# Causal attention between two half-weighted feed-forward layers with packed quantised weights

A Trainium2 kernel in raw Bass, and a series of changes to it. Each change is traced through the code, then its result is given.

The program runs six phases one after another: weight unpacking, a feed-forward, the q, k and v projections, attention, the output projection and a second feed-forward. The attention phase walks 32 groups, each a 512-query tile of one pair of heads, in 160 steps of two key blocks. For each group the tensor engine computes score chunks and the vector engine takes their row maxima. Those maxima are split into three bf16 parts on gpsimd, transposed, and sent by DMA into rows `KR` to `KR + 2` of `q_st`, where rows of -1.0 in `k_st` subtract them inside the score matmul. Python schedules (`chunk_at`, `turn_at`, `free_at`) fix where each engine's program places maxima, turns and loads, and counting semaphores order the engines.

## The inputs

The reference program's inputs, by name, type and shape:

~~~text
L0_attn_h: float32 [1, 2048, 256]
L0_attn_Wq: float32 [256, 256]
L0_attn_bq: float32 [256]
L0_attn_Wk: float32 [256, 256]
L0_attn_bk: float32 [256]
L0_attn_Wv: float32 [256, 256]
L0_attn_bv: float32 [256]
L0_attn_Wo: float32 [256, 256]
L0_attn_bo: float32 [256]
L0_ffn_gate_W_packed: int32 [2048, 128]
L0_ffn_gate_scales: float32 [2048, 8]
L0_ffn_up_W_packed: int32 [2048, 128]
L0_ffn_up_scales: float32 [2048, 8]
L0_ffn_down_W_packed: int32 [256, 1024]
L0_ffn_down_scales: float32 [256, 64]
~~~

## The kernel

This version passes the check below. Parts that the changes do not touch are left out, as marked.

~~~python
from contextlib import ExitStack
import concourse.bass as bass
from concourse import mybir
F32 = mybir.dt.float32
F32R = mybir.dt.float32r
BF16 = mybir.dt.bfloat16
I32 = mybir.dt.int32
U8 = mybir.dt.uint8
U16 = mybir.dt.uint16
F16 = mybir.dt.float16
ALU = mybir.AluOpType
ACT = mybir.ActivationFunctionType
AX = mybir.AxisListType
P = 128
T, H, F = 2048, 256, 2048
NH = 16
HD = H // NH
EPS = 1e-5
TT = T // P
BT = 512
NB = T // BT
SUB = BT // P
PL = 2
NQ = F // P
GT = 4
NG = NQ // GT
BLK = 16
PASSES = ((0, 0), (0, 1), (1, 0))
MASKED = -1e30
CREDIT = 2
START = -3e38
NPAIR = NH // 2
HALF = 64
NPART = 3
Q_PARTS = (0, 0, 0, 1, 1, 2)
K_PARTS = (0, 1, 2, 0, 1, 0)
NKB = T // P
KR = len(Q_PARTS) * HD
QSLOTS = 4
KSLOTS = 12
LOADS = 13
SBANKS = 3
MBANKS = 3
PRING = 8
VW = 34
def build_program(nc, h, Wq, bq, Wk, bk, Wv, bv, Wo, bo, gW, gS, uW, uS, dW, dS, out):
    nc.disable_value_cache = True
    outer = ExitStack()
    def tensors(stack, phase):
        return lambda name, shape, dt: stack.enter_context(nc.sbuf_tensor(f"{phase}_{name}", shape, dt))
    with outer:
# ... lines 52 to 63 left out
        psum = outer.enter_context(nc.psum_tensor("psum", [P, 8, BT], F32))
        qk_dram = nc.dram_tensor("qk_parts", (2 * NPART, H, T), BF16, kind="Internal").ap()
        v_dram = nc.dram_tensor("v_rows", (NPAIR, P, NKB, 2 * HD), F32, kind="Internal").ap()
        def as_f32(ap):
            return ap.bitcast(F32)
        def norm_stats(b):
            for i in range(SUB):
                t = b * SUB + i
                last = nc.vector.bn_stats(stats[:, bass.ds(t, 1), :].rearrange("p o c -> p (o c)"),
                                          x[:, bass.ds(t, 1), :].rearrange("p o c -> p (o c)"))
            return last
# ... lines 75 to 83 left out
        def norm_block(dve, s, b, use, xb):
            dve.wait_ge(s["turned"], use + 1)
            for i in range(SUB):
                t = b * SUB + i
                last = nc.vector.tensor_scalar(xb[:, i, :], x[:, bass.ds(t, 1), :].rearrange("p o c -> p (o c)"),
                                               mean_var[:, bass.ds(t, 1), 0], rstd[:, bass.ds(t, 1)],
                                               ALU.subtract, ALU.mult)
            last.then_inc(s["xb"], 1)
        def norm_scalar(act, s):
            act.wait_ge(s["var"], 1)
            nc.scalar.activation(deviation[:, :], var_eps[:, :], ACT.Sqrt).then_inc(s["std"], 1)
        def turn_tensor(xb, bank):
            for pl in range(PL):
                for i in range(SUB):
                    last = nc.tensor.transpose(psum[:, bank + pl, i * P:(i + 1) * P],
                                               xb[:, i, pl::PL], ident[:, :])
            return last
        def dequantise(s):
            with ExitStack() as st:
# ... lines 103 to 113 left out
                NGR = 3 * NG
                def rows(w):
                    return w.rearrange("(c p two) j -> p c two j", p=P, two=2)
                with nc.Block() as block:
# ... lines 118 to 135 left out
                    @block.gpsimd
                    def _(pool):
                        nc.gpsimd.memset(ident[:, :], 0.0).then_inc(s["ident"], 1)
                        pool.wait_ge(s["ident"], 1)
                        nc.gpsimd.affine_select(out=ident[:, :], in_=ident[:, :], compare_op=ALU.not_equal, fill=1.0,
                                                base=0, pattern=[[-1, P]], channel_multiplier=1).then_inc(s["ident"], 1)
                        pool.wait_ge(s["ident"], 2)
                        nc.gpsimd.tensor_copy(identb[:, :], ident[:, :]).then_inc(s["ident"], 1)
                    @block.scalar
                    def _(act):
# ... lines 146 to 159 left out
                        for n in range(NGR + 1):
                            if n < NGR:
                                act.wait_ge(s[f"codes{n}"], 16 if n % 3 < 2 else 32)
                                if n >= 2:
                                    act.wait_ge(s["turned_c"], n - 1)
# ... lines 165 to 199 left out
                        def low_part(n):
                            dve.wait_ge(s["w_hi"], n + 1)
                            nc.vector.tensor_tensor(w_lo[:, n], weight[:, n % 2], as_f32(w_hi[:, n]), ALU.subtract).then_inc(s["w_lo"], 1)
# ... lines 203 to 224 left out
        def ffn(phase, s, store):
            with ExitStack() as st:
# ... lines 227 to 231 left out
                ACC = 6
                SPLIT = NQ // 2
                def loop(engine, block_steps):
                    with engine.Fori(0, NB // 2) as it:
                        block_steps(it * 2, 0, it * 2 + 1)
                        block_steps(it * 2 + 1, 1, it * -2 + 2)
                with nc.Block() as block:
                    @block.tensor
                    def _(pe):
                        def turn(use):
                            pe.wait_ge(s["xb"], use + 1)
                            if not isinstance(use, int):
                                pe.wait_ge(s["xt_lo"], use)
                            turn_tensor(xb, 4).then_inc(s["turned"], 1)
# ... lines 246 to 288 left out
                        def split(use, k):
                            act.wait_ge(s["turned"], use + 2)
                            nc.scalar.activation(xt[:, k, 0, :, :], psum[:, 4:6, :], ACT.Copy).then_inc(s["xt_hi"], 1)
                        def high_part(b, q):
                            u = q % 2
                            n = b * NQ + q
                            act.wait_ge(s["product"], n + 1 + CREDIT)
                            act.wait_ge(s["down"], n + 1)
                            nc.scalar.activation(inner[:, 0, u, :], act_out[:, u, :], ACT.Copy).then_inc(s["inner_hi"], 1)
# ... lines 298 to 320 left out
                        def split(use, k):
                            dve.wait_ge(s["xt_hi"], use + 1)
                            nc.vector.tensor_tensor(xt[:, k, 1, :, :], psum[:, 4:6, :], as_f32(xt[:, k, 0, :, :]),
                                                    ALU.subtract).then_inc(s["xt_lo"], 1)
                        def low_part(b, q):
                            u = q % 2
                            dve.wait_ge(s["inner_hi"], b * NQ + q + 1)
                            nc.vector.tensor_tensor(inner[:, 1, u, :], act_out[:, u, :], as_f32(inner[:, 0, u, :]),
                                                    ALU.subtract).then_inc(s["inner_lo"], 1)
                        def add(b):
                            dve.wait_ge(s["down"], (b + 1) * NQ + CREDIT)
                            for j in range(2):
                                dst = x[:, bass.ds(b * SUB + 2 * j, 2), :].rearrange("p a c -> p (a c)")
                                last = nc.vector.scalar_tensor_tensor(dst, psum[:, ACC + j, :], 0.5, dst, ALU.mult, ALU.add)
                            last.then_inc(s["added"], 1)
                            if not store:
                                dve.wait_ge(s["added"], b + 2)
# ... lines 338 to 364 left out
                    @block.gpsimd
                    def _(pool):
                        pool.sem_inc(s["down"], CREDIT)
                        pool.sem_inc(s["turned"], 1)
                    @block.sync
                    def _(sp):
                        if store:
                            with nc.sync.Fori(0, NB) as b:
                                sp.wait_ge(s["added"], b + 2)
                                sp.dma_start(out[0, bass.ds(b * BT, BT), :].rearrange("(t p) c -> p t c", p=P),
                                             x[:, bass.ds(b * SUB, SUB), :]).then_inc(s["stored"], 16)
                            sp.wait_ge(s["stored"], 16 * NB)
        def qkv(s):
            with ExitStack() as st:
# ... lines 379 to 386 left out
                NU = 4
# ... lines 388 to 392 left out
                SCALE = HD ** -0.5
                def loop(engine, block_steps):
                    with engine.Fori(0, NB // 2) as it:
                        block_steps(it * 2, 0, it * 2 + 1)
                        block_steps(it * 2 + 1, 1, it * -2 + 2)
                with nc.Block() as block:
                    @block.sync
                    def _(sp):
                        for m, w in enumerate((Wq, Wk, Wv)):
                            sp.dma_start(raw[:, m, :, :], w.rearrange("(hh p) c -> p hh c", p=P)).then_inc(s["loaded"], 16)
                        for m, b_ in enumerate((bq, bk)):
                            sp.dma_start(bias[:, m, :], b_.rearrange("(hh p) -> p hh", p=P),
                                         allow_slow_non_contiguous=True).then_inc(s["loaded"], 16)
                        sp.dma_start(bias_v[:, :], bv.rearrange("(o c) -> o c", o=1).broadcast_to([P, H])).then_inc(s["loaded"], 16)
                        def block_steps(b, k, following):
                            for u in range(NU):
# ... lines 409 to 421 left out
                    def _(pe):
                        def turn(use):
                            pe.wait_ge(s["xb"], use + 1)
                            if not isinstance(use, int):
                                pe.wait_ge(s["xt_lo"], use)
                            turn_tensor(xb, 4).then_inc(s["turned"], 1)
# ... lines 428 to 451 left out
                        turn(0)
                        pe.wait_ge(s["loaded"], 96)
                        for m in range(3):
                            if m == 2:
# ... lines 456 to 464 left out
                    def _(act):
                        def split(use, k):
                            act.wait_ge(s["turned"], use + 2)
                            nc.scalar.activation(xt[:, k, 0, :, :], psum[:, 4:6, :], ACT.Copy).then_inc(s["xt_hi"], 1)
# ... lines 469 to 477 left out
                        def block_steps(b, k, following):
                            for u in range(NU):
# ... lines 480 to 482 left out
                                nc.scalar.activation(full[:, u, :], psum[:, u, :], ACT.Identity,
                                                     scale=SCALE if kind == 0 else 1.0,
                                                     bias=bias_q[:, half:half + 1] if kind == 0 else bias[:, 1, half:half + 1]
                                                     ).then_inc(s["full"], 1)
                                part(b, u, 0)
# ... lines 488 to 493 left out
                        split(0, 0)
                        act.wait_ge(s["loaded"], 96)
                        nc.scalar.activation(bias_q[:, :], bias[:, 0, :], ACT.Copy, scale=SCALE).then_inc(s["bias_q"], 1)
                        for m in range(3):
# ... lines 498 to 503 left out
                    def _(dve):
                        def split(use, k):
                            dve.wait_ge(s["xt_hi"], use + 1)
                            nc.vector.tensor_tensor(xt[:, k, 1, :, :], psum[:, 4:6, :], as_f32(xt[:, k, 0, :, :]),
                                                    ALU.subtract).then_inc(s["xt_lo"], 1)
                        def lesser(b, u, j):
                            n = b * NU + u
                            dve.wait_ge(s[f"part_{j + 1}"], n + 1)
                            if j == 0:
                                nc.vector.tensor_tensor(rest[:, u, :], full[:, u, :], parts[:, u, 0, :], ALU.subtract).then_inc(s["rest"], 1)
                            else:
                                nc.vector.tensor_tensor(parts[:, u, 2, :], rest[:, u, :], parts[:, u, 1, :], ALU.subtract).then_inc(s["part_3"], 1)
                        def block_steps(b, k, following):
# ... lines 517 to 539 left out
                        loop(nc.vector, block_steps)
                    @block.gpsimd
                    def _(pool):
                        pool.sem_inc(s["turned"], 1)
                        for u in range(NU):
                            pool.sem_inc(s[f"part_out{u}"], 16)
                            pool.sem_inc(s[f"v_out{u}"], 16)
        def attention(s):
            groups = [(qt, p) for half in range(2) for p in range(NPAIR) for qt in (2 * half, 2 * half + 1)]
            NG_A = len(groups)
            steps = [(g, kb) for g, (qt, _) in enumerate(groups) for kb in range(0, SUB * (qt + 1), 2)]
            NS = len(steps)
            begin = [next(d for d, e in enumerate(steps) if e[0] == g) for g in range(NG_A)] + [NS]
            NL = NG_A // 2
            def places():
                first, before, owner, at = [], [], [None] * KSLOTS, 0
                for n in range(NL):
                    size = groups[2 * n + 1][0] + 1
                    if at + size > KSLOTS:
                        at = 0
                    first.append(at)
                    old = [owner[k] for k in range(at, at + size)] + [n - QSLOTS]
                    before.append(max(o for o in old if o is not None))
                    for k in range(at, at + size):
                        owner[k] = n
                    at += size
                return first, before
            slot, before = places()
            def free_at(n):
                return begin[2 * before[n] + 2] + 1 if before[n] >= 0 else (-1, -1, 0, 3)[n]
            chunks = [(g, i, c) for g, (qt, _) in enumerate(groups) for i in range(SUB) for c in range(qt + 1)]
            LEAD = 4
            def chunk_steps():
                room = [3 if d < 8 or 34 <= d < 48 else 2 for d in range(NS)]
                at, d = [], NS - 1
                for g, _, _ in reversed(chunks):
                    loaded = free_at(g // 2) + 6 if g >= 4 else -1
                    d = min(d, begin[g] - 1 - LEAD)
                    while d > loaded and not room[d]:
                        d -= 1
                    d = max(d, loaded)
                    if d >= 0:
                        room[d] -= 1
                    at.append(max(d, -1))
                return at[::-1]
            chunk_at = chunk_steps()
            ends = [max(e for e, c in enumerate(chunks) if c[0] == g) for g in range(NG_A)]
            turn_at = [-1] + [chunk_at[ends[g]] + 2 if chunk_at[ends[g]] >= 0 else 0 for g in range(1, NG_A)]
            def turned(d):
                return [g for g in range(NG_A) if turn_at[g] == d]
            def maxima_behind(d, j):
                mine = [(e, hd) for e, a in enumerate(chunk_at) if a == d for hd in range(2)]
                return mine[len(mine) * CUTS[j] // 10:len(mine) * CUTS[j + 1] // 10]
            CUTS = (0, 3, 5, 8, 10)
            def ended(d):
                return steps[d][0] if d == NS - 1 or steps[d + 1][0] != steps[d][0] else None
            def gathered(d):
                return ended(d - 2) if 2 <= d < NS else None
            def x_numbers():
                n, turns, gathers = 0, {}, {}
# ... lines 600 to 606 left out
                gathers[NG_A - 1] = n
                return turns, gathers
            turn_use, gather_use = x_numbers()
            S0, M0, O0, X0 = 0, 3, 6, 7
            def first_query(qt, kb):
                at = max(0, P * (kb - SUB * qt))
                return 0 if (qt, kb) == (0, 1) else at
            masks = [(d, j) for d, (g, kb) in enumerate(steps) if kb >= SUB * groups[g][0] for j in range(4)]
            with ExitStack() as st:
                tb = tensors(st, "attn")
                q_st = tb("q_st", [P, 2, QSLOTS, 2 * BT], BF16)
                k_st = tb("k_st", [P, 2, KSLOTS, BT], BF16)
                prob = tb("prob", [P, PRING, BT], F32)
                vals = tb("vals", [P, KSLOTS * SUB, VW], F32)
                o_sb = tb("o_sb", [P, 2, BT], F32)
                pick = tb("pick", [P, VW], F32)
# ... lines 623 to 632 left out
                with nc.Block() as block:
                    @block.sync
                    def _(sp):
                        def load(n, j):
                            qt, p = groups[2 * n]
                            b, k0, keys = n % QSLOTS, slot[n], (qt + 2) * BT
                            hd, j = divmod(j, 6)
                            rows = slice(p * 2 * HD + hd * HD, p * 2 * HD + (hd + 1) * HD)
                            if hd == 2:
                                sp.dma_start(vals[:, k0 * SUB:(k0 + qt + 2) * SUB, 1:1 + 2 * HD], v_dram[p, :, 0:SUB * (qt + 2), :]
                                             ).then_inc(s[f"stack{b}"], 16)
                            elif j < 3:
                                j, n, part = ((0, 3, 0), (3, 2, 1), (5, 1, 2))[j]
                                sp.dma_start(q_st[j * HD:(j + n) * HD, hd, b, :], qk_dram[part, rows, qt * BT:keys].unsqueeze(0).broadcast_to(
                                                 [n, HD, 2 * BT])).then_inc(s[f"stack{b}"], 16)
                            else:
                                j, n = ((0, 3), (3, 2), (5, 1))[j - 3]
                                sp.dma_start(k_st[j * HD:(j + n) * HD, hd, k0:k0 + qt + 2, :].rearrange("p c t -> p (c t)"),
                                             qk_dram[NPART:NPART + n, rows, 0:keys]).then_inc(s[f"stack{b}"], 16)
                        def max_row(g):
                            sp.wait_ge(s["max_rows"], g + 1)
                            b, o = g // 2 % QSLOTS, g % 2 * BT
                            for hd in range(2):
                                sp.dma_start(q_st[KR:KR + NPART, hd, b, o:o + BT], max_rows[NPART * SUB * hd:NPART * SUB * (hd + 1), g % 2, :]
                                             ).then_inc(s[f"max_in{g % 4}"], 16)
                        for n in range(2):
                            for j in range(LOADS):
                                load(n, j)
                        for d in range(-1, NS):
                            for g in turned(d):
                                max_row(g)
                            for n in range(2, NL):
                                for j in range(LOADS):
                                    if free_at(n) + j // 3 == d:
                                        if j == 0 and before[n] >= 0:
                                            sp.wait_ge(s["weighted"], begin[2 * before[n] + 2])
                                        load(n, j)
                    @block.gpsimd
                    def _(pool):
                        nc.gpsimd.tensor_copy(identb[:, :], ident[:, :]).then_inc(s["made"], 1)
                        nc.gpsimd.memset(mask[:, :], 0.0).then_inc(s["made"], 1)
                        pool.wait_ge(s["made"], 2)
                        nc.gpsimd.affine_select(out=mask[:, BT - P:BT], in_=mask[:, BT - P:BT], compare_op=ALU.is_ge, fill=MASKED,
                                                base=0, pattern=[[-1, P]], channel_multiplier=1).then_inc(s["made"], 1)
                        pool.wait_ge(s["made"], 3)
                        nc.gpsimd.memset(pick[:, :], 0.0).then_inc(s["made"], 1)
                        n = 4
                        for hd, (first, den) in enumerate(((1, 0), (HD - 1, 2 * HD - 1))):
                            for k in range(2):
                                row = 32 * (2 * hd + k)
                                for cols, r in ((pick[:, hd * HD:(hd + 1) * HD], row + first), (pick[:, 2 * HD + hd:2 * HD + hd + 1], row + den)):
                                    pool.wait_ge(s["made"], n)
                                    nc.gpsimd.affine_select(out=cols, in_=cols, compare_op=ALU.not_equal, fill=1.0, base=-r,
                                                            pattern=[[-1, cols.shape[1]]], channel_multiplier=1).then_inc(s["made"], 1)
                                    n += 1
                        nc.gpsimd.memset(vals[:, :, 0:1], 1.0).then_inc(s["made"], 1)
                        nc.gpsimd.memset(vals[:, :, VW - 1:VW], 1.0).then_inc(s["made"], 1)
                        def split_max(g):
                            pool.wait_ge(s["row_max"], g + 1)
                            if g >= 2:
                                pool.wait_ge(s["x_full"], turn_use[g - 2] + 1)
                            if g >= 1:
                                pool.wait_ge(s["max_parts"], g)
                            nc.gpsimd.tensor_copy(max_parts[:, g % 2, :, 0, :], row_max[:, g % 2]).then_inc(s["max_step"], 1)
                            pool.wait_ge(s["max_step"], 3 * g + 1)
                            nc.gpsimd.tensor_tensor(max_rest[:, :, :], row_max[:, g % 2], max_parts[:, g % 2, :, 0, :],
                                                    ALU.subtract).then_inc(s["max_step"], 1)
                            pool.wait_ge(s["max_step"], 3 * g + 2)
                            nc.gpsimd.tensor_copy(max_parts[:, g % 2, :, 1, :], max_rest[:, :, :]).then_inc(s["max_step"], 1)
                            pool.wait_ge(s["max_step"], 3 * g + 3)
                            nc.gpsimd.tensor_tensor(max_parts[:, g % 2, :, 2, :], max_rest[:, :, :], max_parts[:, g % 2, :, 1, :],
                                                    ALU.subtract).then_inc(s["max_parts"], 1)
                        def mask_prob(d, j):
                            g, kb = steps[d]
                            qt = groups[g][0]
                            kb += j // 2
                            at = first_query(qt, kb)
                            wide = 2 * P if (qt, kb) == (0, 1) else P
                            t = prob[:, (4 * d + j) % PRING, at:at + wide]
                            pool.wait_ge(s["exp"], 4 * d + j + 1)
                            nc.gpsimd.affine_select(out=t, in_=t, compare_op=ALU.is_ge, fill=0.0, base=P - wide,
                                                    pattern=[[1, wide]], channel_multiplier=-1).then_inc(s["masked"], 1)
                        for d in range(-1, NS):
                            for g in range(NG_A):
                                if chunk_at[ends[g]] == d:
                                    split_max(g)
                            for j in range(4):
                                if (d, j) in masks:
                                    mask_prob(d, j)
                    @block.tensor
                    def _(pe):
                        def score(d, j):
                            g, kb = steps[d]
                            qt, b, k0 = groups[g][0], g // 2 % QSLOTS, slot[g // 2]
                            k, hd = divmod(j, 2)
                            at = first_query(qt, kb + k)
                            n = 4 * d + j
                            if kb == 0 and j == 0:
                                pe.wait_ge(s[f"max_in{g % 4}"], 32 * (g // 4 + 1))
                                if g == 2:
                                    pe.wait_ge(s["late_ones"], 1)
                            if n >= SBANKS:
                                pe.wait_ge(s["exp"], n - SBANKS + 1)
                            rows = slice(0, KR + NPART)
                            c, o = divmod(kb + k, SUB)
                            nc.tensor.matmul(psum[:, S0 + n % SBANKS, at:BT], k_st[rows, hd, k0 + c, o * P:(o + 1) * P],
                                             q_st[rows, hd, b, g % 2 * BT + at:g % 2 * BT + BT], start=True, stop=True).then_inc(s["scored"], 1)
                        def maxima(e, hd):
                            g, i, c = chunks[e]
                            qt, b, k0 = groups[g][0], g // 2 % QSLOTS, slot[g // 2]
                            if i == 0 and c == 0 and hd == 0:
                                pe.wait_ge(s[f"stack{b}"], LOADS * 16 * (g // 2 // QSLOTS + 1))
                            n = 2 * e + hd
                            if n >= MBANKS:
                                pe.wait_ge(s["max_read"], n - MBANKS + 1)
                            cols = BT if c < qt else P * (i + 1)
                            nc.tensor.matmul(psum[:, M0 + n % MBANKS, 0:cols], q_st[0:KR, hd, b, g % 2 * BT + i * P:g % 2 * BT + (i + 1) * P],
                                             k_st[0:KR, hd, k0 + c, 0:cols], start=True, stop=True).then_inc(s["max_scored"], 1)
                        def turn_max(g):
                            pe.wait_ge(s["max_parts"], g + 1)
                            if turn_use[g]:
                                pe.wait_ge(s["x_free"], turn_use[g])
                            nc.tensor.transpose(psum[0:2 * NPART * SUB, X0, 0:HALF].bitcast(BF16),
                                                max_parts[:, g % 2].rearrange("p a b c -> p (a b c)"), identb[:, :]
                                                ).then_inc(s["x_full"], 1)
                        def weigh(d):
                            g, kb = steps[d]
                            qt, k0 = groups[g][0], slot[g // 2]
                            pe.wait_ge(s["exp"], 4 * d + 4)
                            done = sum(1 for e, _ in masks if e <= d)
                            if kb >= SUB * qt:
                                pe.wait_ge(s["masked"], done)
                            if kb == 0 and g:
                                pe.wait_ge(s["o_copied"], g)
                            for hd in range(2):
                                for k in range(2):
                                    at = first_query(qt, kb + k)
                                    r = 32 * (2 * hd + k)
                                    last = nc.tensor.matmul(psum[r:r + 32, O0, at:BT],
                                                            vals[:, k0 * SUB + kb + k, 2 * hd:2 * hd + 32],
                                                            prob[:, (4 * d + 2 * k + hd) % PRING, at:BT], start=(kb == 0),
                                                            stop=(kb == SUB * (qt + 1) - 2), skip_group_check=True)
                            last.then_inc(s["weighted"], 1)
                        def gather(g):
                            pe.wait_ge(s["o_copied"], g + 1)
                            pe.wait_ge(s["x_free"], gather_use[g])
                            for i in range(SUB):
                                last = nc.tensor.matmul(psum[:, X0, i * VW:(i + 1) * VW], o_sb[:, g % 2, i * P:(i + 1) * P], pick[:, :],
                                                        start=True, stop=True)
                            last.then_inc(s["x_full"], 1)
                        pe.wait_ge(s["ones"], 1)
                        for e, a in enumerate(chunk_at):
                            if a < 0:
                                for hd in range(2):
                                    maxima(e, hd)
                            if e == ends[0] + 3:
                                pe.wait_ge(s["made"], 14)
                                turn_max(0)
                        for d in range(NS):
                            for j in range(4):
                                score(d, j)
                                for e, hd in maxima_behind(d, j):
                                    maxima(e, hd)
                                if j == 2 and gathered(d) is not None:
                                    gather(gathered(d))
                            for g in turned(d):
# ... lines 799 to 804 left out
                    def _(act):
                        def copy_out(g):
                            act.wait_ge(s["weighted"], begin[g + 1])
                            if g >= 2:
                                act.wait_ge(s["x_full"], gather_use[g - 2] + 1)
                            nc.scalar.activation(o_sb[:, g % 2, :], psum[:, O0, :], ACT.Copy).then_inc(s["o_copied"], 1)
# ... lines 811 to 819 left out
                        for d, (g, kb) in enumerate(steps):
                            if d >= 2:
                                act.wait_ge(s["weighted"], d - 1)
                            for j in range(4):
                                at = first_query(groups[g][0], kb + j // 2)
                                n = 4 * d + j
                                act.wait_ge(s["scored"], n + 1)
                                nc.scalar.activation(prob[:, n % PRING, at:BT], psum[:, S0 + n % SBANKS, at:BT],
                                                     ACT.Exp).then_inc(s["exp"], 1)
                            for t in turned(d):
                                copy_max(t)
                            if d >= 1 and ended(d - 1) is not None:
                                copy_out(ended(d - 1))
                        copy_out(NG_A - 1)
                    @block.vector
                    def _(dve):
                        def maxima(e, hd):
                            g, i, c = chunks[e]
                            qt = groups[g][0]
                            n = 2 * e + hd
                            bank = M0 + n % MBANKS
                            to = part_max[:, g % 2, hd, i, c:c + 1]
                            if i == 0 and c == 0 and hd == 0 and g >= 2:
                                dve.wait_ge(s["row_max"], g - 1)
                            if c == qt and any(b[2] == groups[b[0]][0] for b in chunks[:e]):
                                before_it = max(f for f in range(e) if chunks[f][2] == groups[chunks[f][0]][0])
                                dve.wait_ge(s["max_read"], 2 * before_it + hd + 1)
                            dve.wait_ge(s["max_scored"], n + 1)
                            if c < qt:
                                nc.vector.tensor_reduce(to, psum[:, bank, :], AX.X, ALU.max).then_inc(s["max_read"], 1)
                            else:
                                cols = P * (i + 1)
                                nc.vector.tensor_tensor_reduce(out=junk[:, hd, 0:cols], in0=psum[:, bank, 0:cols],
                                                               in1=mask[:, BT - cols:BT], scale=1.0, scalar=START,
                                                               op0=ALU.add, op1=ALU.max, accum_out=to).then_inc(s["max_read"], 1)
                            if e == ends[g] and hd == 1:
                                dve.wait_ge(s["max_read"], n + 1)
                                if g >= 2:
                                    dve.wait_ge(s["max_parts"], g - 1)
                                nc.vector.tensor_reduce(row_max[:, g % 2], part_max[:, g % 2, :, :, 0:qt + 1], AX.X, ALU.max
                                                        ).then_inc(s["row_max"], 1)
                        def normalise(g):
                            qt, p = groups[g]
                            dve.wait_ge(s["x_full"], gather_use[g] + 1)
                            if g:
                                dve.wait_ge(s["x_free"], gather_use[g - 1] + 1)
                            got = psum[:, X0, 0:SUB * VW].rearrange("p (i c) -> p i c", c=VW)
                            nc.vector.reciprocal(rden[:, :, :], got[:, :, 2 * HD:]).then_inc(s["rden"], 1)
                            dve.wait_ge(s["rden"], g + 1)
                            nc.vector.tensor_tensor(heads[:, qt * SUB:(qt + 1) * SUB, p * 2 * HD:(p + 1) * 2 * HD].rearrange(
                                                        "p i (a c) -> p i a c", c=HD),
                                                    got[:, :, 0:2 * HD].rearrange("p i (a c) -> p i a c", c=HD),
                                                    rden[:, :, :].unsqueeze(3).broadcast_to([P, SUB, 2, HD]),
                                                    ALU.mult).then_inc(s["x_free"], 1)
                        nc.vector.memset(k_st[KR:P, :, 0:2, :], -1.0).then_inc(s["ones"], 1)
                        dve.wait_ge(s["made"], 3)
                        for e, a in enumerate(chunk_at):
                            if a < 0:
                                for hd in range(2):
                                    maxima(e, hd)
                        nc.vector.memset(k_st[KR:P, :, 2:KSLOTS, :], -1.0).then_inc(s["late_ones"], 1)
                        for d in range(NS):
                            for j in range(4):
                                for e, hd in maxima_behind(d, j):
                                    maxima(e, hd)
                                if j == 2 and gathered(d) is not None:
                                    normalise(gathered(d))
                        normalise(NG_A - 1)
        def project(s):
            with ExitStack() as st:
                tb = tensors(st, "proj")
                raw = tb("raw_o", [P, 2, H], F32)
                wfull = tb("wfull_o", [P, PL, H], F32)
                wt = tb("wt_o", [P, 2, PL, H], F32R)
                bias = tb("bias_o", [P, H], F32)
                xb = tb("xb", [P, SUB, H], F32)
                ot = tb("ot", [P, 2, 2, PL, BT], F32R)
                def loop(engine, block_steps):
                    with engine.Fori(0, NB // 2) as it:
                        block_steps(it * 2, 0, it * 2 + 1)
                        block_steps(it * 2 + 1, 1, it * -2 + 2)
                with nc.Block() as block:
                    @block.sync
                    def _(sp):
                        sp.dma_start(raw[:, :, :], Wo.rearrange("(hh p) c -> p hh c", p=P)).then_inc(s["loaded"], 16)
                        sp.dma_start(bias[:, :], bo.rearrange("(o c) -> o c", o=1).broadcast_to([P, H])).then_inc(s["loaded"], 16)
                    @block.gpsimd
                    def _(pool):
                        pool.wait_ge(s["loaded"], 32)
                        for b in range(NB):
                            tiles = x[:, b * SUB:(b + 1) * SUB, :]
                            nc.gpsimd.tensor_tensor(tiles, tiles, bias[:, :].unsqueeze(1).broadcast_to([P, SUB, H]),
                                                    ALU.add).then_inc(s["biased"], 1)
                    @block.tensor
                    def _(pe):
                        def turn(use):
                            pe.wait_ge(s["xb"], use + 1)
                            if not isinstance(use, int):
                                pe.wait_ge(s["ot_lo"], use)
                            turn_tensor(xb, 4).then_inc(s["turned"], 1)
# ... lines 920 to 932 left out
                        turn(0)
                        pe.wait_ge(s["loaded"], 32)
                        for pl in range(PL):
                            for hh in range(2):
# ... lines 937 to 942 left out
                        def fetch(b, use):
                            act.wait_ge(s["turned"], use + 1)
                            nc.scalar.activation(xb[:, :, :], heads[:, bass.ds(b * SUB, SUB), :], ACT.Copy).then_inc(s["xb"], 1)
                        def split(use, k):
                            act.wait_ge(s["turned"], use + 2)
                            nc.scalar.activation(ot[:, k, 0, :, :], psum[:, 4:6, :], ACT.Copy).then_inc(s["ot_hi"], 1)
                        def block_steps(b, k, following):
                            fetch(following, b + 1)
                            split(b + 1, 1 - k)
# ... lines 952 to 959 left out
                        def split(use, k):
                            dve.wait_ge(s["ot_hi"], use + 1)
                            nc.vector.tensor_tensor(ot[:, k, 1, :, :], psum[:, 4:6, :], as_f32(ot[:, k, 0, :, :]),
                                                    ALU.subtract).then_inc(s["ot_lo"], 1)
# ... lines 964 to 970 left out
                                    split(b + 1, 1 - k)
                            dve.wait_ge(s["added"], (b + 2) * SUB)
                            norm_stats(b)
                        dve.sem_inc(s["added"], SUB)
                        split(0, 0)
                        dve.wait_ge(s["wfull"], 1)
                        nc.vector.tensor_copy(wt[:, 0, :, :], wfull[:, :, :]).then_inc(s["wt_hi"], 1)
                        dve.wait_ge(s["wt_hi"], 1)
                        nc.vector.tensor_tensor(wt[:, 1, :, :], wfull[:, :, :], as_f32(wt[:, 0, :, :]), ALU.subtract).then_inc(s["wt_lo"], 1)
                        loop(nc.vector, block_steps)
        NORM = "aggr var std rstd xb "
        W_SEMS = "scales x ident turned_s wide turned_c byte turned weight w_hi w_lo step value " + " ".join(f"codes{n}" for n in range(3 * NG))
        F_SEMS = NORM + "turned gu product inner_lo down added xt_hi xt_lo gelu inner_hi stored"
        Q_SEMS = NORM + ("loaded wt wfull wt_hi wt_lo turned xt_hi xt_lo full unit v_sum v bias_q part_1 part_2 part_3 rest "
                         "part_out0 part_out1 part_out2 part_out3 v_out0 v_out1 v_out2 v_out3")
        A_SEMS = ("stack0 stack1 stack2 stack3 max_in0 max_in1 max_in2 max_in3 made ones late_ones scored exp masked weighted "
                  "o_copied max_scored max_read x_full x_free row_max max_step max_parts max_rows rden")
        O_SEMS = "xb loaded wt wfull wt_hi wt_lo turned ot_hi ot_lo summed added biased"
        def named(phase, names):
            return {n: outer.enter_context(nc.semaphore(f"{phase}_{n}")) for n in names.split()}
        dequantise(named("dequant", W_SEMS))
        ffn("ffn1", named("ffn1", F_SEMS), False)
        qkv(named("qkv", Q_SEMS))
        attention(named("attn", A_SEMS))
        project(named("proj", O_SEMS))
        ffn("ffn2", named("ffn2", F_SEMS), True)
_INS = ["L0_attn_h", "L0_attn_Wq", "L0_attn_bq", "L0_attn_Wk", "L0_attn_bk", "L0_attn_Wv", "L0_attn_bv", "L0_attn_Wo",
        "L0_attn_bo", "L0_ffn_gate_W_packed", "L0_ffn_gate_scales", "L0_ffn_up_W_packed", "L0_ffn_up_scales",
        "L0_ffn_down_W_packed", "L0_ffn_down_scales"]
def kernel(**inputs):
    import numpy as _np
# ... lines 1002 to 1006 left out
    for name in _INS:
        a = _np.ascontiguousarray(inputs[name])
        arrays[f"in_{name}"] = a
        args.append(nc.dram_tensor(f"in_{name}", a.shape, _mybir.dt.from_np(a.dtype), kind="ExternalInput").ap())
    args.append(nc.dram_tensor("out", (1, T, H), F32, kind="ExternalOutput").ap())
    build_program(nc, *args)
    r = _run(nc, [arrays], core_ids=[0])
    return r.results[0]["out"]
~~~

## The check

Each version is built for the chip and then run in the instruction-level simulator with its race detector on. The run must end, and the outputs must be finite and agree with the reference within bounds. A version can fail by a data race (a PSUM bank conflict among them), a semaphore race, a deadlock, NaN or inf, wrong values, a read of memory that it has not written, or a refusal by the build. The simulator fills memory that was never written with NaN and refuses most reads of bytes that still belong to an earlier tile.

## Change 1, to the kernel above

~~~diff
--- before.py
+++ after.py
@@ -871,7 +871,7 @@
                                                     got[:, :, 0:2 * HD].rearrange("p i (a c) -> p i a c", c=HD),
                                                     rden[:, :, :].unsqueeze(3).broadcast_to([P, SUB, 2, HD]),
                                                     ALU.mult).then_inc(s["x_free"], 1)
-                        nc.vector.memset(k_st[KR:P, :, 0:2, :], -1.0).then_inc(s["ones"], 1)
+                        nc.vector.memset(k_st[KR:P, :, 0:4, :], -1.0).then_inc(s["ones"], 1)
                         dve.wait_ge(s["made"], 3)
                         for e, a in enumerate(chunk_at):
                             if a < 0:
~~~

The change widens the vector engine's first memset of `k_st` rows `KR:P` from slots `0:2` to slots `0:4`, leaving the later memset of slots `2:KSLOTS` in place. Two things are to be checked: whether the two writes of slots `2:4` are ordered against each other, and whether every `score` that reads those rows of slots `2:4` is ordered after both.

Both memsets stand in the vector engine's program, with the 12 chunks of groups 0 and 1 between them, two heads each. The first increments `ones`, and `pe.wait_ge(s["ones"], 1)` stands ahead of every tensor-engine `maxima`. The vector `maxima` of chunk 0 waits for `max_scored` at 1, which the tensor engine posts behind that wait. The second memset is issued after all 24 of those reads, so a chain of semaphores places it after the first write of slots `2:4`. Both write -1.0.

`places` gives slots 0 and 1 to pair 0 and slots 2 and 3 to pair 1. Groups 0 and 1 therefore score in `0:2` only. The first `score` in `2:4` is group 2's at step 6, and it waits for `late_ones` at 1. That semaphore has one increment, the second memset's, and later scores follow in the same program.

The maxima that run meanwhile read rows `0:KR`, and `load` writes `k_st` rows 0 to 95. Neither touches rows 96 to 127, and no wait is added.

Verdict: it passes the check.

Result: the version passed the check.

## Change 2, to the kernel above

~~~diff
--- before.py
+++ after.py
@@ -566,14 +566,14 @@
                 return first, before
             slot, before = places()
             def free_at(n):
-                return begin[2 * before[n] + 2] + 1 if before[n] >= 0 else (-1, -1, 0, 3)[n]
+                return begin[2 * before[n] + 2] + 1 if before[n] >= 0 else -1
             chunks = [(g, i, c) for g, (qt, _) in enumerate(groups) for i in range(SUB) for c in range(qt + 1)]
             LEAD = 4
             def chunk_steps():
                 room = [3 if d < 8 or 34 <= d < 48 else 2 for d in range(NS)]
                 at, d = [], NS - 1
                 for g, _, _ in reversed(chunks):
-                    loaded = free_at(g // 2) + 6 if g >= 4 else -1
+                    loaded = free_at(g // 2) + 6 if before[g // 2] >= 0 else -1
                     d = min(d, begin[g] - 1 - LEAD)
                     while d > loaded and not room[d]:
                         d -= 1
@@ -655,16 +655,16 @@
                             for hd in range(2):
                                 sp.dma_start(q_st[KR:KR + NPART, hd, b, o:o + BT], max_rows[NPART * SUB * hd:NPART * SUB * (hd + 1), g % 2, :]
                                              ).then_inc(s[f"max_in{g % 4}"], 16)
-                        for n in range(2):
+                        for n in range(QSLOTS):
                             for j in range(LOADS):
                                 load(n, j)
                         for d in range(-1, NS):
                             for g in turned(d):
                                 max_row(g)
-                            for n in range(2, NL):
+                            for n in range(QSLOTS, NL):
                                 for j in range(LOADS):
                                     if free_at(n) + j // 3 == d:
-                                        if j == 0 and before[n] >= 0:
+                                        if j == 0:
                                             sp.wait_ge(s["weighted"], begin[2 * before[n] + 2])
                                         load(n, j)
                     @block.gpsimd
@@ -729,8 +729,6 @@
                             n = 4 * d + j
                             if kb == 0 and j == 0:
                                 pe.wait_ge(s[f"max_in{g % 4}"], 32 * (g // 4 + 1))
-                                if g == 2:
-                                    pe.wait_ge(s["late_ones"], 1)
                             if n >= SBANKS:
                                 pe.wait_ge(s["exp"], n - SBANKS + 1)
                             rows = slice(0, KR + NPART)
@@ -871,13 +869,12 @@
                                                     got[:, :, 0:2 * HD].rearrange("p i (a c) -> p i a c", c=HD),
                                                     rden[:, :, :].unsqueeze(3).broadcast_to([P, SUB, 2, HD]),
                                                     ALU.mult).then_inc(s["x_free"], 1)
-                        nc.vector.memset(k_st[KR:P, :, 0:2, :], -1.0).then_inc(s["ones"], 1)
+                        nc.vector.memset(k_st[KR:P, :, :, :], -1.0).then_inc(s["ones"], 1)
                         dve.wait_ge(s["made"], 3)
                         for e, a in enumerate(chunk_at):
                             if a < 0:
                                 for hd in range(2):
                                     maxima(e, hd)
-                        nc.vector.memset(k_st[KR:P, :, 2:KSLOTS, :], -1.0).then_inc(s["late_ones"], 1)
                         for d in range(NS):
                             for j in range(4):
                                 for e, hd in maxima_behind(d, j):
@@ -983,7 +980,7 @@
         F_SEMS = NORM + "turned gu product inner_lo down added xt_hi xt_lo gelu inner_hi stored"
         Q_SEMS = NORM + ("loaded wt wfull wt_hi wt_lo turned xt_hi xt_lo full unit v_sum v bias_q part_1 part_2 part_3 rest "
                          "part_out0 part_out1 part_out2 part_out3 v_out0 v_out1 v_out2 v_out3")
-        A_SEMS = ("stack0 stack1 stack2 stack3 max_in0 max_in1 max_in2 max_in3 made ones late_ones scored exp masked weighted "
+        A_SEMS = ("stack0 stack1 stack2 stack3 max_in0 max_in1 max_in2 max_in3 made ones scored exp masked weighted "
                   "o_copied max_scored max_read x_full x_free row_max max_step max_parts max_rows rden")
         O_SEMS = "xb loaded wt wfull wt_hi wt_lo turned ot_hi ot_lo summed added biased"
         def named(phase, names):
~~~

The change issues the first `QSLOTS` pairs' loads up front, drops the load floor for their maxima, and replaces both `k_st` memsets by one signalled on `ones`, removing `late_ones`. Two things are to be checked: whether those pairs occupy disjoint places in `q_st`, `k_st` and `vals`, and whether the wait on `ones` orders the memset before every `score` that reads rows from `KR`.

Pairs 0 to 3 have `n % QSLOTS` = 0, 1, 2, 3 in `q_st`. With size 2 each, `places` puts them at `k_st` slots 0-1, 2-3, 4-5 and 6-7, which are second-dimension indices 0-7, 8-15, 16-23 and 24-31 of `vals`. Their `before` values are -4 to -1, so none displaces an earlier pair, and each has its own `stack` semaphore with 13 × 16 = 208. `sp` issues all four ahead of its first `max_row`, so no wait stands in front of them. Without the floors, group 4's chunks fall at steps 5, 5, 6, 6 and the other groups keep theirs; `stack2` needs nothing from step 5. Every `n` from 4 up has `before[n] >= 0`, so the bare `if j == 0:` keeps its wait.

`ones` has a single increment, from the memset of rows `KR:P` over all 12 slots. `pe.wait_ge(s["ones"], 1)` stands first in the tensor engine's program, ahead of every `score`. `load` fills `k_st` rows 0 to 95 only, so rows 96 to 98 keep -1.0. Both uses of `late_ones` go together with its name in `A_SEMS`.

Verdict: it passes the check.

Result: the version passed the check.

## Change 3, to the kernel above

~~~diff
--- before.py
+++ after.py
@@ -566,7 +566,7 @@
                 return first, before
             slot, before = places()
             def free_at(n):
-                return begin[2 * before[n] + 2] + 1 if before[n] >= 0 else (-1, -1, 0, 3)[n]
+                return begin[2 * before[n] + 2] + 1 if before[n] >= 0 else (-1, -1, 1, 6)[n]
             chunks = [(g, i, c) for g, (qt, _) in enumerate(groups) for i in range(SUB) for c in range(qt + 1)]
             LEAD = 4
             def chunk_steps():
~~~

The change moves the first loads of pairs 2 and 3 from steps 0 and 3 to steps 1 and 6, which also raises their floors in `chunk_steps`. Two things are to be checked: whether `load` issues each pair's transfers without a circular wait between `max_row` and `maxima`, and whether `turn_at` for groups 4 to 7 still precedes each group's first `score`.

Pair 2's 13 transfers fall at `sp` steps 1 to 5 and pair 3's at 6 to 10. The floors become 7 and 12, so group 4 has all four chunks at step 7 and group 6 all four at step 12. The first `stack2` wait follows `score(7, 0)`, which needs `exp` at 26, in ACT's step 6. ACT is then past its `copy_max(3)` call of step 5, the one that `max_row(3)` stands behind, so `sp` reaches pair 2's last load.

The `stack3` wait follows `score(12, 0)`, which needs `exp` at 46, in ACT's step 11. ACT has by then waited for `weighted` at 10 and passed `copy_max(4)` of step 9. That covers what `sp` meets before pair 3's end: `weighted` at 6 in step 7 and `max_row(4)` in step 9. No circle forms.

The last chunks of groups 4 to 7 sit at steps 7, 9, 12 and 15. Adding 2 gives `turn_at` 9, 11, 14 and 17, against first scores at 12, 14, 18 and 20.

Verdict: it passes the check.

Result: the version passed the check.

## Change 4, to the kernel above

~~~diff
--- before.py
+++ after.py
@@ -729,7 +729,7 @@
                             n = 4 * d + j
                             if kb == 0 and j == 0:
                                 pe.wait_ge(s[f"max_in{g % 4}"], 32 * (g // 4 + 1))
-                                if g == 2:
+                                if g == 4:
                                     pe.wait_ge(s["late_ones"], 1)
                             if n >= SBANKS:
                                 pe.wait_ge(s["exp"], n - SBANKS + 1)
~~~

The change moves the tensor engine's wait on `late_ones` from the first `score` of group 2 to the first `score` of group 4. Two things are to be checked: whether the wait on `max_in2` already orders group 2's scores after the memset of `k_st` slots `2:KSLOTS`, and whether `chunk_at` places group 2's last maxima after that memset in the vector engine's program.

Group 2 is the first to score in slots `2:4`, at step 6, where it still waits for `max_in2` at 32, the two transfers of `max_row(2)`. They carry group 2's maxima, which `split_max(2)` takes up only when `row_max` reaches 3. The vector engine makes that third increment at chunk 15, so the wait covers the memset if chunk 15 stands behind it in the vector program.

Chunks 0 to 11 have `chunk_at` -1 and run above the memset. Chunks 12 to 15 have steps 0, 0, 0, 1 and run in the `for d in range(NS)` loop below it. The Trainium skill, "TensorE: Matmul & The Clock Gate", gives the vector engine a strict FIFO.

The tensor engine's bank waits show the same order directly. The `max_read` count is 24 before the memset; `maxima(13, 1)` in step 0 waits for 25, and `maxima(23, 1)` in step 3 for 45, which is 21 vector reads behind it. Group 3 scores later in the same program, and `late_ones` still reaches 1 for group 4.

Verdict: it passes the check.

Result: the version passed the check.

## Change 5, to the kernel above

~~~diff
--- before.py
+++ after.py
@@ -573,7 +573,7 @@
                 room = [3 if d < 8 or 34 <= d < 48 else 2 for d in range(NS)]
                 at, d = [], NS - 1
                 for g, _, _ in reversed(chunks):
-                    loaded = free_at(g // 2) + 6 if g >= 4 else -1
+                    loaded = free_at(g // 2) + 6 if before[g // 2] >= 0 else -1
                     d = min(d, begin[g] - 1 - LEAD)
                     while d > loaded and not room[d]:
                         d -= 1
~~~

The change lets `chunk_steps` schedule the maxima of groups 4 to 7 without the floor of `free_at` plus 6, while their loads keep their steps. Two things are to be checked: whether `load` can issue all of pairs 2 and 3 before the tensor engine blocks on `stack2` or `stack3`, and whether `split_max`, `turn_max` and `maxima` keep an acyclic order of waits under the new `chunk_at`.

`free_at(2) + j // 3` runs from 0 to 4, and for pair 3 from 3 to 7. `before` is -2 and -1 there, so both floors go. Filling `room` backwards then gives group 4 steps 5, 5, 6, 6 in place of four at 6, and every other group its former steps. Up to step 4 `sp` blocks only in `max_row` for groups 0, 1 and 2, at -1, 0 and 3. Ahead of group 4's first maxima stands `score(5, 0)`, which needs `exp` at 18, in ACT's step 4, behind the `copy_max(2)` call of step 3. So `stack2` reaches 208 with nothing from step 5. Group 6 starts at step 10; pair 3's last load at 7 stands behind `max_row(3)` of step 5.

Chunk 27, group 4's last, stays at 6, so `split_max(4)` stays at Pool's step 6 and `turn_at[4]` at 8, before step 12. Chunk 24 needs `max_read` at 46, from chunk 22 in step 3, and its vector side needs `row_max` at 3, from step 1. Each wait points to earlier work.

Verdict: it passes the check.

Result: the version passed the check.
